# A change to a kernel

A Trainium2 kernel in raw Bass. Each change is traced through the code before it is run; then its result is given, and at the end why.

## The inputs

The reference program's inputs, by name, type and shape:

~~~text
L0_attn_x: float32 [4, 1024, 128]
L0_attn_phazor_init_re: float32 [128]
L0_attn_phazor_init_im: float32 [128]
L0_attn_phazor_angle: float32 [128]
L0_attn_ln_minus_ln_phazor_abs: float32 [128]
L0_attn_last_conv_re: float32 [128]
L0_attn_last_conv_im: float32 [128]
L0_attn_ln_phazor_scale: float32 [128]
L0_ffn_w_gate: float32 [352, 128]
L0_ffn_w_up: float32 [352, 128]
L0_ffn_w_down: float32 [128, 352]
~~~

## The kernel

This version passes the check below. Parts that the changes do not touch are left out, as marked.

~~~python
import math
import concourse.bass as bass
from concourse import mybir
from contextlib import ExitStack
def build(nc, x_in, params_in, w_in, out):
    F32, BF16, I32 = mybir.dt.float32, mybir.dt.bfloat16, mybir.dt.int32
    ALU = mybir.AluOpType
    ACT = mybir.ActivationFunctionType
    X_AXIS = mybir.AxisListType.X
    B, L, D = x_in.shape
    P = 128
    I = w_in.shape[1] - 6 * P
    NCH = 3
    ROWS = [min(P, I - P * c) for c in range(NCH)]
    CUT = [min(P * c, I - P) for c in range(NCH)]
    TWICE = P * (NCH - 1) - CUT[-1]
    BLK = 16
    TG = 4
    PAIR = 2
    GT = TG * P
    HALVES = L // GT
    NG = B * HALVES
    NT = B * L // P
    NP = NT // PAIR
    XB = D // BLK
    HB = I // BLK
    WB = w_in.shape[1] // BLK
    HBP = PAIR * HB
    XBG = TG * XB
    GU = 2 * NCH * P
    FIRST = 4
    TINY = 1e-12
    NUDGE = 1.0 + 2.0 ** -22
    K = 2.0 ** 22
    FLOOR = 1.5 * K
    BEND = 2.0 ** 23 / 12
    BASE = 2.0 ** 24 / 3
    ROUND = 1.5 * 2.0 ** 23
    x_tiles = x_in.rearrange("b (h p j) d -> (b h) p j d", j=TG, p=P)
    out_tiles = out.rearrange("b (h p j) d -> (b h) p j d", j=TG, p=P)
    ctx = ExitStack()
    with ctx:
        def sb(name, shape, dt=F32):
            return ctx.enter_context(nc.sbuf_tensor(name, shape, dt))
        def ps(name, shape):
            return ctx.enter_context(nc.psum_tensor(name, shape, F32))
        def sem(name):
            return ctx.enter_context(nc.semaphore(name))
        x_all = sb("x_all", [P, NT, D])
        par = sb("par", [P, 7])
        w_raw = sb("w_raw", [P, WB * BLK])
        w_q = sb("w_q", [P, WB * BLK])
        w_v = sb("w_v", [P, GU])
        w_sq = sb("w_sq", [P, GU], BF16)
        w_big = sb("w_big", [P, GU], BF16)
        w_amax = sb("w_amax", [P, WB])
        w_scale = sb("w_scale", [P, WB])
        w_inv = sb("w_inv", [P, WB])
        wg_T = sb("wg_T", [P, I])
        wu_T = sb("wu_T", [P, I])
        wd_T = sb("wd_T", [P, NCH, D])
        ident = sb("ident", [P, P])
        plus = sb("plus", [P, P], BF16)
        minus = sb("minus", [P, P], BF16)
        consts = sb("consts", [P, 11])
        above = sb("above", [P, HBP + XBG])
        steps = sb("steps", [P, GT + 1], I32)
        turns = sb("turns", [P, GT + 1])
        whole = sb("whole", [P, GT + 1])
        fold = sb("fold", [P, GT + 1])
        diag = [sb(f"diag{k}", [P, P]) for k in range(3)]
        cos_t = sb("cos_t", [P, GT + 1])
        sin_t = sb("sin_t", [P, GT + 1])
        in_tab = sb("in_tab", [P, 2, GT])
        out_tab = sb("out_tab", [P, 2, GT])
        turned = sb("turned", [P, B, 4])
        vec = sb("vec", [P, 24])
        expo = sb("expo", [P, 1], I32)
        bn = sb("bn", [P, NT, 6])
        apart = sb("apart", [P, NT])
        within = sb("within", [P, NT])
        rstd = sb("rstd", [P, NT])
        shift = sb("shift", [P, NT])
        xn = [sb(f"xn{k}", [P, GT]) for k in range(3)]
        xv = [sb(f"xv{k}", [P, GT]) for k in range(3)]
        xsq = sb("xsq", [P, GT])
        xbig = [sb(f"xbig{k}", [P, GT], BF16) for k in range(2)]
        xt = [sb(f"xt{k}", [P, GT]) for k in range(2)]
        xn_T = [sb(f"xn_T{k}", [P, GT]) for k in range(2)]
        xq_T = [sb(f"xq_T{k}", [P, GT]) for k in range(2)]
        u = [sb(f"u{k}", [P, 2, GT]) for k in range(2)]
        state = [sb(f"state{k}", [P, 2, GT]) for k in range(2)]
        y = [sb(f"y{k}", [P, 2, GT]) for k in range(3)]
        den = [sb(f"den{k}", [P, HBP + XBG]) for k in range(4)]
        inv = [sb(f"inv{k}", [P, HBP + XBG]) for k in range(2)]
        den_x = [sb(f"den_x{g}", [P, XBG]) for g in range(FIRST)]
        inv_x = [sb(f"inv_x{g}", [P, XBG]) for g in range(FIRST)]
        wd_v = sb("wd_v", [P, I])
        wd_sq = sb("wd_sq", [P, I])
        wd_big = sb("wd_big", [P, I], BF16)
        silu = [sb(f"silu{k}", [P, PAIR, I]) for k in range(2)]
        big = [sb(f"big{k}", [P, PAIR, I], BF16) for k in range(2)]
        hn = [sb(f"hn{k}", [P, PAIR, I], BF16) for k in range(3)]
        ht = [sb(f"ht{k}", [P, PAIR, I]) for k in range(2)]
        hsq = sb("hsq", [P, PAIR, I])
        hq = [sb(f"hq{k}", [P, PAIR, I]) for k in range(3)]
        hq_T = [sb(f"hq_T{k}", [P, NCH * P]) for k in range(3)]
        ps_u = ps("ps_u", [P, 2 * PAIR, 512])
        ps_g = ps("ps_g", [P, 512])
        ps_x = ps("ps_x", [P, 512])
        ps_h = ps("ps_h", [P, 512])
        ps_o = ps("ps_o", [P, 512])
        s_par = sem("par_loaded")
        s_w = sem("w_loaded")
        s_x = [sem(f"x_loaded{g}") for g in range(NG)]
        s_const = sem("const_columns")
        s_idz = sem("ident_zeroed")
# ... lines 118 to 151 left out
        s_wT = sem("w_transposed")
        s_wTc = sem("w_T_copied")
        s_wcut = sem("w_overlap_cleared")
        s_bn = sem("moments_ready")
        s_ln = [sem(f"ln_step_{n}") for n in range(2)]
        s_stats = sem("ln_ready")
        s_xn = sem("xn_tiles_ready")
        s_xam = sem("x_amax_ready")
        s_xden = sem("first_x_scales")
        s_xrc = sem("first_x_inverses")
        s_xv = sem("xv_ready")
        s_xsq = sem("x_squared")
        s_xbig = sem("xbig_ready")
        s_xt = sem("xt_ready")
        s_xr = sem("x_rounded")
        s_xq = sem("xq_ready")
        s_xnT = sem("xn_transposed")
        s_xnTc = sem("xn_T_copied")
        s_xqT = sem("xq_transposed")
        s_xqTc = sem("xq_T_copied")
        s_u = sem("u_halves_ready")
        s_scan = [sem(f"scans_done_{n}") for n in ("re", "im")]
        s_y = sem("y_halves_ready")
        s_gate = sem("gate_done")
        s_up = sem("up_done")
        s_silu = sem("silu_done")
        s_h = sem("h_done")
        s_ham = sem("h_amax_ready")
        s_above = sem("h_scales_above_tiny")
        s_den = sem("h_scales_ready")
        s_own = sem("scales_by_vector")
        s_rc = sem("h_inverses_ready")
        s_hv = sem("hv_ready")
        s_big = sem("big_ready")
        s_ht = sem("ht_ready")
        s_hn = sem("hn_ready")
        s_hnp = sem("hn_by_gpsimd")
        s_hsq = sem("h_squared")
        s_hq = sem("hq_ready")
        s_hqe = sem("last_hq_ready")
        s_hT = sem("h_transposed")
        s_hTc = sem("h_T_copied")
        s_down = sem("out_tile_summed")
        s_oc = sem("out_copied")
        s_store = sem("stored")
        block = ctx.enter_context(nc.Block())
        (V_CR, V_CI, V_ANG, V_LND, V_LASTR, V_LASTI, V_SC) = range(7)
        def blocks(ap):
            return ap.rearrange("p (b e) -> p b e", e=BLK)
        def spread(ap):
            return ap.unsqueeze(2).to_broadcast([ap.shape[0], ap.shape[1], BLK])
        def flat(t):
            return t.rearrange("p j n -> p (j n)")
        def col(n):
            return vec[:, n:n + 1]
        def p(n):
            return par[:, n:n + 1]
        theta, decay, gate, neg_gate = col(2), col(10), col(11), col(12)
        first_re, first_im, neg_turn = col(18), col(19), col(20)
        base_c, quarter_c, round_c, unround_c, tiny_c, neg_tiny_c = (consts[:, n:n + 1] for n in range(6))
        def factor_c(n):
            return consts[:, 5 + n:6 + n]
        X_COLS = slice(HBP, HBP + XBG)
        def in_tiles(t):
            return t.rearrange("d (p j) -> d j p", j=TG)
        def slot(q):
            return ps_u[:, q % 2 * PAIR:(q % 2 + 1) * PAIR, :]
        def in_slot(q, j0=0, j1=PAIR):
            return slot(q)[:, j0:j1, 0:I]
        def slot_blocks(q, j0=0, j1=PAIR):
            return in_slot(q, j0, j1).rearrange("p j (b e) -> p j b e", e=BLK)
        def maxima(q):
            return slot(q)[:, 0, I:I + HBP + XBG]
        def sums(n, count):
            return [ps_h[:, k * count:(k + 1) * count] for k in range(5)]
        def decay_row(q, j):
            return slot(q)[:, j, 511:512].to_broadcast([P, GT])
        def h_bank(t):
            return ps_h if t < NT - 1 else slot(NP - 2)[:, 1, :]
        def pair_scales(t, j0=0, j1=PAIR):
            a = t[:, j0 * HB:j1 * HB].rearrange("p (j b) -> p j b", b=HB).unsqueeze(3)
            return a.to_broadcast([P, j1 - j0, HB, BLK])
        def x_scale(g):
            return den_x[g][:, :] if g < FIRST else den[(2 * g - 5) % 4][:, X_COLS]
        def x_inverse(g):
            return inv_x[g][:, :] if g < FIRST else inv[1][:, X_COLS]
        def with_x(q):
            return q % 2 == 1 and FIRST <= (q + 5) // 2 < NG
        def hq_blocks(q, j0=0, j1=PAIR):
            return hq[q % 3][:, j0:j1, :].rearrange("p j (b e) -> p j b e", e=BLK)
        def hn_blocks(q, j0=0, j1=PAIR):
            return hn[q % 3][:, j0:j1, :].rearrange("p j (b e) -> p j b e", e=BLK)
        def w_bank(n):
            return ps_u[:, n, 0:NCH * D]
        def w_cols(n):
            return slice(n * NCH * D, (n + 1) * NCH * D)
        LAST = NP - 1
        CLEFT = 17
        OWN = (0, 1, 2, 3, LAST)
        def n_own(q):
            return sum(1 for k in OWN if k <= q)
        def n_late(q):
            return q + 1 - n_own(q)
        SETTLED = 4
        U_ONCE = (2, 3, 4, 5, 6, 7)
        Y_ONCE = (1, 2, 3, 4, 5, 6)
        def parts(q):
            return ((0, PAIR),) if q < LAST else tuple((j, j + 1) for j in range(PAIR))
        def done(q, n=None):
            return q + 1 if q < LAST else LAST + 1 + (PAIR - 1 if n is None else n)
        BACK = (12, 13, 14,)
        def n_back(q):
            return sum(1 for k in BACK if k <= q)
        def hn_count(q, n=None):
            return done(q, n) - n_back(q)
        def x_part(g, n):
            return ((0, GT // 2), (GT // 2, GT))[n] if g == 0 else (0, GT)
        def x_done(g, n=1):
            return g + 1 + n
        @block.sync
        def _(sp):
            for g in range(NG):
                if g == HALVES:
                    sp.dma_start(w_raw[:, :], w_in[:, :]).then_inc(s_w, 16)
                sp.dma_start(x_all[:, g * TG:(g + 1) * TG, :], x_tiles[g]).then_inc(s_x[g], 16)
            for g in range(NG - 1):
                sp.wait_ge(s_oc, g + 1)
                sp.dma_start(out_tiles[g], x_all[:, g * TG:(g + 1) * TG, :]).then_inc(s_store, 16)
            for n, (j0, j1) in enumerate(((0, 2), (2, 3), (3, 4))):
                sp.wait_ge(s_oc, NG + n + 1)
                sp.dma_start(out_tiles[NG - 1][:, j0:j1, :],
                             x_all[:, (NG - 1) * TG + j0:(NG - 1) * TG + j1, :]).then_inc(s_store, 16)
            sp.wait_ge(s_store, 16 * (NG + 2))
        @block.gpsimd
        def _(pool):
            pool.iota(steps[:, :], pattern=[[1, GT + 1]], base=0, channel_multiplier=0).then_inc(s_iota, 1)
            pool.memset(ident[:, :], 0.0).then_inc(s_idz, 1)
            for c, value in ((base_c, BASE), (quarter_c, math.pi / 2), (round_c, ROUND), (unround_c, -ROUND),
                             (tiny_c, TINY * NUDGE), (neg_tiny_c, -TINY * NUDGE)):
                pool.memset(c, value).then_inc(s_const, 1)
            for n in range(1, 6):
                pool.memset(factor_c(n), 1.0 / math.factorial(n)).then_inc(s_const, 1)
            pool.wait_ge(s_idz, 1)
            pool.affine_select(out=ident[:, :], in_=ident[:, :], compare_op=ALU.not_equal, fill=1.0,
                               base=0, pattern=[[-1, P]], channel_multiplier=1).then_inc(s_ident, 1)
            pool.wait_ge(s_theta, 2)
            pool.wait_ge(s_iota, 1)
            pool.tensor_scalar(turns[:, :], steps[:, :], theta, 0.0, ALU.mult, ALU.add).then_inc(s_turns, 1)
            n_v = [0]
            def v_step(ins):
                n_v[0] += 1
                ins.then_inc(s_vec, 1)
                pool.wait_ge(s_vec, n_v[0])
            LN2_HI = 0.693145751953125
            LN2_LO = math.log(2.0) - LN2_HI
            def decay_rates():
                pool.wait_ge(s_dexp, 1)
                v_step(pool.tensor_tensor(col(3), col(0), p(V_SC), ALU.mult))
                v_step(pool.tensor_scalar(col(4), col(3), 87.0, -87.0, ALU.min, ALU.max))
                v_step(pool.tensor_scalar(col(5), col(4), 1.0 / math.log(2.0), ROUND, ALU.mult, ALU.add))
                v_step(pool.tensor_scalar(col(6), col(5), 1.0, -ROUND, ALU.mult, ALU.add))
                v_step(pool.tensor_scalar(col(7), col(6), LN2_HI, None, ALU.mult))
                v_step(pool.tensor_tensor(col(7), col(7), col(4), ALU.subtract))
                v_step(pool.tensor_scalar(col(8), col(6), LN2_LO, col(7), ALU.mult, ALU.add))
                v_step(pool.tensor_scalar(expo[:, :], col(6), -(2.0 ** 23), 127 * 2.0 ** 23, ALU.mult, ALU.add))
                v_step(pool.tensor_scalar(col(9), col(8), 1.0 / math.factorial(7), 1.0 / math.factorial(6),
                                          ALU.mult, ALU.add))
            def decay_and_gate():
                pool.wait_ge(s_horner, 6)
                v_step(pool.tensor_tensor(decay, col(9), expo[:, :].bitcast(F32), ALU.mult))
                v_step(pool.tensor_scalar(gate, decay, -1.0, 1.0, ALU.mult, ALU.add))
                pool.tensor_scalar(neg_gate, gate, -1.0, None, ALU.mult).then_inc(s_decay, 1)
            def part_turns():
                pool.wait_ge(s_whole, 2)
                pool.tensor_tensor(turns[:, :], turns[:, :], whole[:, :], ALU.subtract).then_inc(s_frac, 1)
            def first_state():
                pool.wait_ge(s_sin, 1)
# ... lines 329 to 347 left out
            def shift_x(g, n=1):
                c0, c1 = x_part(g, n)
                pool.wait_ge(s_xbig, x_done(g, n))
                pool.tensor_tensor(xt[g % 2][:, c0:c1], xbig[g % 2][:, c0:c1], xv[g % 3][:, c0:c1],
                                   ALU.subtract).then_inc(s_xt, 1)
            def shift_back_x(g, n=1):
                c0, c1 = x_part(g, n)
                pool.wait_ge(s_xt, x_done(g, n))
                pool.tensor_tensor(xt[g % 2][:, c0:c1], xbig[g % 2][:, c0:c1], xt[g % 2][:, c0:c1],
                                   ALU.subtract).then_inc(s_xr, 1)
            def scale_x(g, n=1):
                c0, c1 = x_part(g, n)
                pool.wait_ge(s_xr, x_done(g, n))
                pool.tensor_tensor(blocks(xv[g % 3][:, c0:c1]), blocks(xt[g % 2][:, c0:c1]),
                                   spread(x_scale(g)[:, c0 // BLK:c1 // BLK]), ALU.mult).then_inc(s_xq, 1)
            def divide_down():
                pool.wait_ge(s_winv, 1)
                pool.tensor_tensor(blocks(wd_v[:, :]), blocks(w_raw[:, GU:]), spread(w_inv[:, GU // BLK:]),
                                   ALU.mult).then_inc(s_dv, 1)
# ... lines 367 to 410 left out
            def scale_last_h():
                pool.wait_ge(s_hn, hn_count(LAST, 0))
                pool.wait_ge(s_hT, PAIR * (LAST - 2))
                pool.tensor_tensor(hq_blocks(LAST, 0, 1), hn_blocks(LAST, 0, 1), pair_scales(den[LAST % 4], 0, 1),
                                   ALU.mult).then_inc(s_hq, 1)
            def scale_rest_of_last_h():
                pool.wait_ge(s_hn, hn_count(LAST))
                pool.tensor_tensor(hq_blocks(LAST, 1, 2)[:, :, CLEFT:HB, :], hn_blocks(LAST, 1, 2)[:, :, CLEFT:HB, :],
                                   pair_scales(den[LAST % 4], 1, 2)[:, :, CLEFT:HB, :], ALU.mult).then_inc(s_hq, 1)
            def cut_down():
                pool.wait_ge(s_wTc, 3)
                pool.memset(wd_T[0:TWICE, NCH - 1, :], 0.0).then_inc(s_wcut, 1)
            decay_rates()
            part_turns()
# ... lines 425 to 459 left out
            for q in range(SETTLED, NP):
                g = q // 2
                if q % 2 == 0:
                    if g - 1 in Y_ONCE:
                        modulate_both(g - 1)
                    else:
                        modulate(g - 1, 0)
                        modulate(g - 1, 1)
                    if g + 2 < NG:
                        divide_x(g + 2)
                    if g not in U_ONCE:
# ... lines 471 to 474 left out
                else:
                    if g + 2 < NG:
                        shift_x(g + 2)
                        shift_back_x(g + 2)
# ... lines 479 to 483 left out
                    scale_h(q - 1)
                    if g + 2 < NG:
                        scale_x(g + 2)
                    if g + 1 < NG:
                        if g + 1 in U_ONCE:
                            demodulate_both(g + 1)
# ... lines 490 to 494 left out
        def _(act):
# ... lines 496 to 499 left out
            TURN = 2 * math.pi * (1 - 2.0 ** -22)
            def turns_up():
                act.wait_ge(s_const, 11)
                act.wait_ge(s_turns, 1)
                act.activation(whole[:, :], turns[:, :], ACT.Identity, bias=round_c).then_inc(s_whole, 1)
# ... lines 505 to 511 left out
            def whole_turns():
                act.wait_ge(s_whole, 1)
                act.activation(whole[:, :], whole[:, :], ACT.Identity, bias=unround_c).then_inc(s_whole, 1)
            def sine():
                act.wait_ge(s_frac, 1)
                act.activation(sin_t[:, :], turns[:, :], ACT.Sin, scale=TURN).then_inc(s_sin, 1)
            def fold_turns():
                act.wait_ge(s_frac, 1)
                act.activation(fold[:, :], turns[:, :], ACT.Abs).then_inc(s_fold, 1)
            def cosine():
                act.wait_ge(s_fold, 1)
                act.activation(cos_t[:, :], fold[:, :], ACT.Sin, bias=quarter_c, scale=-TURN).then_inc(s_cos, 1)
            def diagonal(n):
                act.wait_ge(s_ident, 1)
                act.mul(diag[n][:, :], ident[:, :], (p(V_CR), p(V_CI))[n]).then_inc(s_diag, 1)
            def neg_diagonal():
                act.wait_ge(s_diag, 1)
                act.mul(diag[2][:, :], diag[0][:, :], -1.0).then_inc(s_diag, 1)
            def copy_in_table(n):
                act.wait_ge(s_tab, n + 1)
                act.copy(in_tab[:, n, :], ps_o[:, :]).then_inc(s_intab, 1)
            def out_table_re():
                act.wait_ge(s_decay, 1)
                act.wait_ge(s_cos, 1)
                act.mul(out_tab[:, 0, :], cos_t[:, 0:GT], gate).then_inc(s_outtab, 1)
            def out_table_im():
                act.wait_ge(s_decay, 1)
                act.wait_ge(s_sin, 1)
                act.mul(out_tab[:, 1, :], sin_t[:, 0:GT], neg_gate).then_inc(s_outtab, 1)
            def last_state(b, n):
                return state[b * HALVES % 2][:, n, GT - 1:GT]
            def turn_im(b):
                act.wait_ge(s_scan[1], b * HALVES + 1)
                if b == 0:
                    act.wait_ge(s_init, 7)
                act.mul(turned[:, b, 2:3], last_state(b, 1), neg_turn).then_inc(s_part, 1)
                act.mul(turned[:, b, 3:4], last_state(b, 1), cos_t[:, GT:GT + 1]).then_inc(s_part, 1)
            def turn_re(b):
                act.wait_ge(s_scan[0], b * HALVES + 1)
                act.wait_ge(s_part, 2 * b + 1)
                act.activation(turned[:, b, 0:1], last_state(b, 0), ACT.Identity, scale=cos_t[:, GT:GT + 1],
                               bias=turned[:, b, 2:3]).then_inc(s_turned, 1)
                act.wait_ge(s_part, 2 * b + 2)
                act.activation(turned[:, b, 1:2], last_state(b, 0), ACT.Identity, scale=sin_t[:, GT:GT + 1],
                               bias=turned[:, b, 3:4]).then_inc(s_turned, 1)
            def decay_column(q, j):
# ... lines 558 to 562 left out
                else:
                    act.wait_ge(s_wT, 1)
                act.copy(slot(q)[:, j, 511:512], decay).then_inc(s_dcol, 1)
            def signed_ident(n):
                act.wait_ge(s_ident, 1)
                act.mul((plus, minus)[n][:, :], ident[:, :], (1.0, -1.0)[n]).then_inc(s_signs, 1)
            def square_w(n):
                act.wait_ge(s_wv, n + 1)
                act.activation(w_sq[:, w_cols(n)], w_v[:, w_cols(n)], ACT.Square,
                               scale=math.sqrt(BEND)).then_inc(s_wsq, 1)
            def big_w(n):
                act.wait_ge(s_wsq, n + 1)
                act.activation(w_big[:, w_cols(n)], w_sq[:, w_cols(n)], ACT.Identity, bias=base_c).then_inc(s_wbig, 1)
            def copy_weight(n):
                src, dst = ((ps_u[:, 3, :], wg_T[:, :]), (ps_h, wu_T[:, :]), (ps_o, flat(wd_T[:, :, :])))[n]
                act.wait_ge(s_wT, n + 1)
                act.copy(dst, src[:, 0:dst.shape[1]]).then_inc(s_wTc, 1)
            def square_down():
                act.wait_ge(s_dv, 1)
                act.activation(wd_sq[:, :], wd_v[:, :], ACT.Square, scale=math.sqrt(BEND)).then_inc(s_dsq, 1)
            def big_down():
                act.wait_ge(s_dsq, 1)
                act.activation(wd_big[:, :], wd_sq[:, :], ACT.Identity, bias=base_c).then_inc(s_dbig, 1)
            def normalise(t):
                g, j = t // TG, t % TG
                act.wait_ge(s_stats, 1 if t < 2 * TG else 2)
                if g >= 3 and j == 0:
                    act.wait_ge(s_xv, x_done(g - 3))
                    act.wait_ge(s_xnT, g - 2)
                    act.wait_ge(s_xam, g - 2)
                act.activation(xn[g % 3][:, j * D:(j + 1) * D], x_all[:, t, :], ACT.Identity,
                               scale=rstd[:, t:t + 1], bias=shift[:, t:t + 1]).then_inc(s_xn, 1)
            def square_x(g, n=1):
# ... lines 596 to 607 left out
            def copy_xnT(g):
                act.wait_ge(s_xnT, g + 1)
                if g >= 2:
                    act.wait_ge(s_u, 2 * (g - 1))
                act.copy(in_tiles(xn_T[g % 2][:, :]), ps_x[:, :].rearrange("d (j p) -> d j p", j=TG)).then_inc(s_xnTc, 1)
            def copy_xqT(g, n=1):
                c0, c1 = x_part(g, n)
                act.wait_ge(s_xqT, x_done(g, n))
                if g >= 2:
                    act.wait_ge(s_up, TG * (g - 1))
                act.copy(xq_T[g % 2][:, c0:c1], ps_x[:, c0:c1]).then_inc(s_xqTc, 1)
            def silu_tile(t):
                q, j = t // PAIR, t % PAIR
                act.wait_ge(s_gate, t + 1)
                if q >= 2 and j == 0:
                    act.wait_ge(s_h, q - 1)
                act.activation(silu[q % 2][:, j, :], ps_g[:, 0:I], ACT.Silu).then_inc(s_silu, 1)
            def copy_hT(t):
                act.wait_ge(s_hT, t + 1)
                if t >= 3:
                    act.wait_ge(s_down, t - 2)
                act.copy(hq_T[t % 3][:, :], h_bank(t)[:, 0:NCH * P]).then_inc(s_hTc, 1)
            def square_h(q):
                act.wait_ge(s_hv, done(q))
                if n_back(q) > 1:
                    act.wait_ge(s_big, BACK[n_back(q) - 2] + 1)
                act.activation(hsq[:, :, :], in_slot(q), ACT.Square, scale=math.sqrt(BEND)).then_inc(s_hsq, 1)
            def big_h(q, n=0):
                j0, j1 = parts(q)[n]
                if q >= 2:
                    if q - 2 in BACK:
                        act.wait_ge(s_hnp, n_back(q - 2))
                    else:
                        act.wait_ge(s_hn, hn_count(q - 2))
                if q in BACK:
                    act.wait_ge(s_hsq, n_back(q))
                    act.activation(big[q % 2][:, :, :], hsq[:, :, :], ACT.Identity, bias=base_c).then_inc(s_big, 1)
                    return
                act.wait_ge(s_hv, done(q, n))
                act.activation(big[q % 2][:, j0:j1, :], in_slot(q, j0, j1), ACT.Abs, scale=K).then_inc(s_big, 1)
            def scales_above(q):
                n = HBP + (XBG if with_x(q) else 0)
                act.wait_ge(s_ham, q + 1)
                if with_x(q):
                    act.wait_ge(s_xam, (q + 5) // 2 + 1)
                if n_late(q) > 1:
                    act.wait_ge(s_den, n_late(q) - 1)
                act.activation(above[:, 0:n], maxima(q)[:, 0:n], ACT.Relu, scale=NUDGE / 6,
                               bias=neg_tiny_c).then_inc(s_above, 1)
            def scales(q):
                n = HBP + (XBG if with_x(q) else 0)
                act.wait_ge(s_above, n_late(q))
                act.wait_ge(s_hq, q - 3)
                if with_x(q):
                    act.wait_ge(s_xq, x_done((q + 5) // 2 - 2))
                act.activation(den[q % 4][:, 0:n], above[:, 0:n], ACT.Identity, bias=tiny_c).then_inc(s_den, 1)
            def copy_tile_out(t, bank):
                act.wait_ge(s_down, t + 1)
                act.copy(x_all[:, t, :], bank[:, 0:D]).then_inc(s_oc, 1)
            def copy_out(g):
                act.wait_ge(s_down, TG * (g + 1))
                act.copy(flat(x_all[:, g * TG:(g + 1) * TG, :]), ps_o[:, :]).then_inc(s_oc, 1)
            signed_ident(0)
            signed_ident(1)
            turns_up()
            whole_turns()
            horner(5)
            horner(4)
            horner(3)
            horner(2)
            horner(1)
            horner(0)
            diagonal(0)
            diagonal(1)
            neg_diagonal()
            normalise(0)
            normalise(1)
            normalise(2)
            normalise(3)
            sine()
            fold_turns()
            cosine()
            normalise(4)
            normalise(5)
            square_w(0)
            big_w(0)
            square_w(1)
            big_w(1)
            square_x(0, 0)
            big_x(0, 0)
            square_x(0, 1)
            big_x(0, 1)
            normalise(6)
            normalise(7)
            copy_in_table(0)
            copy_weight(0)
            copy_xqT(0, 0)
            copy_weight(1)
            for q in range(2):
                for j in range(PAIR):
                    decay_column(q, j)
            silu_tile(0)
            silu_tile(1)
            copy_xqT(0, 1)
            square_x(1)
            big_x(1)
            silu_tile(2)
            copy_in_table(1)
            silu_tile(3)
            copy_xnT(0)
            big_h(0)
            square_down()
            big_down()
            copy_xqT(1)
            out_table_re()
            out_table_im()
            silu_tile(4)
            normalise(8)
            normalise(9)
            normalise(10)
            normalise(11)
            silu_tile(5)
            copy_xnT(1)
            normalise(12)
            normalise(13)
            normalise(14)
            normalise(15)
            big_h(1)
            square_x(2)
            big_x(2)
            copy_weight(2)
            silu_tile(6)
            copy_hT(0)
            silu_tile(7)
            copy_hT(1)
            turn_im(0)
            turn_re(0)
            copy_xqT(2)
            big_h(2)
            normalise(16)
            normalise(17)
            normalise(18)
            normalise(19)
            silu_tile(8)
            copy_hT(2)
            square_x(3)
            big_x(3)
            silu_tile(9)
            copy_hT(3)
            copy_xnT(2)
            normalise(20)
            normalise(21)
            big_h(3)
            normalise(22)
            normalise(23)
            for q in range(SETTLED, NP):
                g = q // 2
                if q < LAST:
                    silu_tile(2 * q + 2)
                copy_hT(2 * q - 4)
                if q % 2 == 0:
                    copy_out(g - 2)
                    if g % HALVES:
                        turn_im(g // HALVES)
                        turn_re(g // HALVES)
                    silu_tile(2 * q + 3)
                    copy_hT(2 * q - 3)
                    scales_above(q)
                    scales(q)
                    if g + 1 < NG:
                        copy_xqT(g + 1)
                    if g + 2 < NG:
                        square_x(g + 2)
                        big_x(g + 2)
                else:
                    if g + 4 < NG:
                        normalise((g + 4) * TG)
                        normalise((g + 4) * TG + 1)
                    if q < LAST:
                        silu_tile(2 * q + 3)
                    copy_hT(2 * q - 3)
                    if g + 4 < NG:
                        normalise((g + 4) * TG + 2)
                    if q < LAST:
                        scales_above(q)
                        scales(q)
                    if g + 1 < NG:
                        copy_xnT(g + 1)
                    if g + 4 < NG:
                        normalise((g + 4) * TG + 3)
                    if q == LAST:
                        copy_out(NG - 2)
                        copy_hT(NT - 4)
                if q in BACK:
                    square_h(q)
                if q < LAST:
                    big_h(q)
            big_h(LAST, 0)
            big_h(LAST, 1)
            copy_hT(NT - 3)
            copy_tile_out(NT - 4, ps_o)
            copy_tile_out(NT - 3, slot(LAST - 1)[:, 0, :])
            copy_hT(NT - 2)
            copy_hT(NT - 1)
            copy_tile_out(NT - 2, ps_x)
            copy_tile_out(NT - 1, ps_g)
        @block.tensor
        def _(pe):
            pe.wait_ge(s_ident, 1)
            def warm(bank, n):
                for _n in range(n):
                    pe.transpose(bank[:, 0:P], ident[:, :], ident[:, :])
            def place_w(n):
                pe.wait_ge(s_wv, n + 1)
                pe.matmul(w_bank(n), ident[:, :], w_v[:, w_cols(n)], start=True, stop=False)
            def round_w(n):
                pe.wait_ge(s_signs, 2)
                pe.wait_ge(s_wbig, n + 1)
                pe.matmul(w_bank(n), plus[:, :], w_big[:, w_cols(n)], start=False, stop=False)
                pe.matmul(w_bank(n), minus[:, :], w_big[:, w_cols(n)], start=False, stop=True).then_inc(s_wr, 1)
            def place_down():
                pe.wait_ge(s_dv, 1)
                pe.wait_ge(s_intab, 2)
                pe.matmul(ps_o[:, 0:I], ident[:, :], wd_v[:, :], start=True, stop=False)
            def round_down():
                pe.wait_ge(s_dbig, 1)
                pe.matmul(ps_o[:, 0:I], plus[:, :], wd_big[:, :], start=False, stop=False)
                pe.matmul(ps_o[:, 0:I], minus[:, :], wd_big[:, :], start=False, stop=True).then_inc(s_dr, 1)
            def turn_weight(n):
                if n < 2:
                    pe.wait_ge(s_wq, n + 1)
                else:
                    pe.wait_ge(s_dq, 1)
                for c in range(NCH):
                    if n < 2:
                        dst = (ps_u[:, 3, :], ps_h)[n]
                        w = w_q[0:ROWS[c], (n * NCH + c) * D:(n * NCH + c + 1) * D]
                        m = pe.transpose(dst[:, c * P:c * P + ROWS[c]], w, ident[0:ROWS[c], 0:ROWS[c]])
                    else:
                        w = w_q[:, 2 * NCH * D + CUT[c]:2 * NCH * D + CUT[c] + P]
                        m = pe.transpose(ps_o[:, c * P:(c + 1) * P], w, ident[:, :])
                m.then_inc(s_wT, 1)
            def turn_xn(g):
                pe.wait_ge(s_xn, TG * (g + 1))
                pe.wait_ge(s_xqTc, x_done(g))
                for j in range(TG):
                    m = pe.transpose(ps_x[:, j * P:(j + 1) * P], xn[g % 3][:, j * D:(j + 1) * D], ident[:, :])
                m.then_inc(s_xnT, 1)
            def turn_xq(g, n=1):
                c0, c1 = x_part(g, n)
                pe.wait_ge(s_xq, x_done(g, n))
                if g > 0:
                    pe.wait_ge(s_xnTc, g)
                for c in range(c0, c1, P):
                    m = pe.transpose(ps_x[:, c:c + P], xv[g % 3][:, c:c + P], ident[:, :])
                m.then_inc(s_xqT, 1)
            def x_cols(t):
                return xq_T[t // TG % 2][:, t % TG * P:(t % TG + 1) * P]
            def wait_for_xq(t):
                if t % TG == 0:
                    pe.wait_ge(s_xqTc, x_done(t // TG, 0 if t == 0 else 1))
                elif t == PAIR:
                    pe.wait_ge(s_xqTc, x_done(0))
            def gate_tile(t):
                if t == 0:
                    pe.wait_ge(s_wTc, 1)
                wait_for_xq(t)
                if t > 0:
                    pe.wait_ge(s_silu, t)
                pe.matmul(ps_g[:, 0:I], x_cols(t), wg_T[:, :], start=True, stop=True).then_inc(s_gate, 1)
            def up_tile(t):
                q, j = t // PAIR, t % PAIR
                if t == 0:
                    pe.wait_ge(s_wTc, 2)
                wait_for_xq(t)
                if t < 2 * PAIR:
                    pe.wait_ge(s_dcol, t + 1)
                if q >= 2 and j == 0:
                    if q - 2 in BACK:
                        pe.wait_ge(s_ht, done(q - 2))
                    else:
                        pe.wait_ge(s_hn, hn_count(q - 2))
                pe.matmul(slot(q)[:, j, 0:I], x_cols(t), wu_T[:, :], start=True, stop=True).then_inc(s_up, 1)
            def in_table(n):
                (d0, d1) = ((diag[0], diag[1]), (diag[1], diag[2]))[n]
                if n == 0:
                    pe.wait_ge(s_diag, 3)
                    pe.wait_ge(s_sin, 1)
                    pe.wait_ge(s_cos, 1)
                else:
                    pe.wait_ge(s_intab, 1)
                pe.matmul(ps_o[:, :], d0[:, :], cos_t[:, 0:GT], start=True, stop=False)
                pe.matmul(ps_o[:, :], d1[:, :], sin_t[:, 0:GT], start=False, stop=True).then_inc(s_tab, 1)
            def turn_h(t):
                q, j = t // PAIR, t % PAIR
                if t == 0:
                    pe.wait_ge(s_stats, 2)
                if t == NT - 1:
                    pe.wait_ge(s_hqe, 1)
                    pe.wait_ge(s_hq, NP + 1)
                elif j == 0:
                    pe.wait_ge(s_hq, q + 1)
                if 0 < t < NT - 1:
                    pe.wait_ge(s_hTc, t)
                for c in range(NCH):
                    m = pe.transpose(h_bank(t)[:, c * P:(c + 1) * P], hq[q % 3][:, j, CUT[c]:CUT[c] + P], ident[:, :])
                m.then_inc(s_hT, 1)
            def place(t):
                if t < NT - 3:
                    return ps_o[:, t % TG * P:(t % TG + 1) * P]
                return (slot(LAST - 1)[:, 0, 0:D], ps_x[:, 0:D], ps_g[:, 0:D])[t - (NT - 3)]
            def sum_parts(t):
                g, j = t // TG, t % TG
                if t == 0:
                    pe.wait_ge(s_wTc, 3)
                if j == 0:
                    pe.wait_ge(s_y, 2 * (g + 1))
                    if t > 0:
                        pe.wait_ge(s_oc, g)
                if t == NT - 3:
                    pe.wait_ge(s_y, 2 * NG)
                    pe.wait_ge(s_ht, LAST)
                if t == NT - 2:
                    pe.wait_ge(s_y, 2 * NG)
                    pe.wait_ge(s_xnTc, NG)
                if t == NT - 1:
                    pe.wait_ge(s_y, 2 * NG)
                    pe.wait_ge(s_silu, NT)
                o = place(t)
                pe.matmul(o, ident[:, :], x_all[:, t, :], start=True, stop=False)
                pe.matmul(o, in_tiles(y[g % 3][:, 0, :])[:, j, :], ident[:, :], start=False, stop=False,
                          is_transpose=True)
                pe.matmul(o, in_tiles(y[g % 3][:, 1, :])[:, j, :], ident[:, :], start=False, stop=False,
                          is_transpose=True)
            def sum_down(t):
                pe.wait_ge(s_hTc, t + 1)
                if t == 0:
                    pe.wait_ge(s_wcut, 1)
                for c in range(NCH):
                    m = pe.matmul(place(t), hq_T[t % 3][:, c * P:(c + 1) * P], wd_T[:, c, :],
                                  start=False, stop=(c == NCH - 1))
                m.then_inc(s_down, 1)
            warm(ps_o, 16)
            place_w(0)
            place_w(1)
            in_table(0)
            round_w(0)
            round_w(1)
            turn_weight(0)
            turn_xq(0, 0)
            turn_weight(1)
            gate_tile(0)
            up_tile(0)
            gate_tile(1)
            turn_xq(0, 1)
            up_tile(1)
            gate_tile(2)
            in_table(1)
            turn_xn(0)
            for q in range(NP):
                a, b = 2 * q - 4, 2 * q - 3
                if q < LAST:
                    gate_tile(2 * q + 3)
                else:
                    sum_parts(NT - 2)
                    sum_parts(NT - 1)
                if q >= 2:
                    turn_h(b)
                if q >= 4 and q % 2 == 0 and q // 2 + 1 < NG:
                    turn_xq(q // 2 + 1)
                if q < LAST:
                    up_tile(2 * q + 2)
                    up_tile(2 * q + 3)
                if q in (0, 2):
                    turn_xq(q // 2 + 1)
                if q + 1 < LAST and (q < SETTLED or q % 2 == 1):
                    gate_tile(2 * q + 4)
                if q >= 2:
                    sum_parts(a)
                    sum_down(a)
                    sum_parts(b)
                    sum_down(b)
                if q % 2 == 0 and q // 2 + 1 < NG:
                    turn_xn(q // 2 + 1)
                if q >= SETTLED and q % 2 == 0 and q + 1 < LAST:
                    gate_tile(2 * q + 4)
                if q >= 1:
                    turn_h(2 * q - 2)
                if q == 0:
                    place_down()
                    round_down()
                if q == 1:
                    turn_weight(2)
            sum_parts(NT - 4)
            turn_h(NT - 3)
            sum_parts(NT - 3)
            sum_down(NT - 4)
            sum_down(NT - 3)
            turn_h(NT - 2)
            turn_h(NT - 1)
            sum_down(NT - 2)
            sum_down(NT - 1)
        @block.vector
        def _(dve):
            def angle_rates():
                dve.wait_ge(s_par, 16)
                dve.tensor_tensor(col(1), p(V_ANG), p(V_SC), ALU.mult).then_inc(s_theta, 1)
            def turn_rates():
                dve.wait_ge(s_theta, 1)
                dve.tensor_scalar(theta, col(1), 1.0 / (2 * math.pi), None, ALU.mult).then_inc(s_theta, 1)
            def moments(t):
                if t % TG == 0:
                    dve.wait_ge(s_x[t // TG], 16)
                dve.bn_stats(bn[:, t, :], x_all[:, t, :]).then_inc(s_bn, 1)
            SPLIT = 2 * TG
            TILES = (slice(0, SPLIT), slice(SPLIT, NT))
            n_ln = [0, 0]
            def ln_step(n, ins):
                n_ln[n] += 1
                ins.then_inc(s_ln[n], 1)
            def of_stats(n, before):
                if before > 0:
                    dve.wait_ge(s_ln[n], before)
                return TILES[n], *sums(n, TILES[n].stop - TILES[n].start)
            def sum_means(n):
                dve.wait_ge(s_bn, TILES[n].stop)
                if n == 1:
                    dve.wait_ge(s_wTc, 2)
                ts, means, rests, gaps, var, part = of_stats(n, 0)
                ln_step(n, dve.tensor_reduce(means, bn[:, ts, 1:5:3], X_AXIS, ALU.add))
            def sum_rests(n):
                ts, means, rests, gaps, var, part = of_stats(n, 0)
                ln_step(n, dve.tensor_reduce(rests, bn[:, ts, 2:6:3], X_AXIS, ALU.add))
            def mean_gaps(n):
                ts, means, rests, gaps, var, part = of_stats(n, 1)
                ln_step(n, dve.scalar_tensor_tensor(gaps, means, 0.5, bn[:, ts, 1], ALU.mult, ALU.subtract))
            def mean_gaps_again(n):
                ts, means, rests, gaps, var, part = of_stats(n, 1)
                ln_step(n, dve.scalar_tensor_tensor(apart[:, ts], means, 0.5, bn[:, ts, 1], ALU.mult, ALU.subtract))
            def var_within(n):
                ts, means, rests, gaps, var, part = of_stats(n, 2)
                ln_step(n, dve.tensor_scalar(within[:, ts], rests, 1.0 / D, 1e-5, ALU.mult, ALU.add))
            def var_apart(n):
                ts, means, rests, gaps, var, part = of_stats(n, 4)
                ln_step(n, dve.tensor_tensor(gaps, gaps, apart[:, ts], ALU.mult))
            def variance(n):
                ts, means, rests, gaps, var, part = of_stats(n, 6)
                ln_step(n, dve.tensor_tensor(var, gaps, within[:, ts], ALU.add))
            def first_guess(n):
                ts, means, rests, gaps, var, part = of_stats(n, 7)
                ln_step(n, dve.tensor_scalar(rstd[:, ts].bitcast(I32), var.bitcast(I32), -0.5, float(0x5f3759df),
                                             ALU.mult, ALU.add))
            def newton_a(n, k):
                ts, means, rests, gaps, var, part = of_stats(n, 8 + 3 * k)
                ln_step(n, dve.tensor_tensor(part, var, rstd[:, ts], ALU.mult))
            def newton_b(n, k):
                ts, means, rests, gaps, var, part = of_stats(n, 9 + 3 * k)
                ln_step(n, dve.scalar_tensor_tensor(part, part, -0.5, rstd[:, ts], ALU.mult, ALU.mult))
            def newton_c(n, k):
                ts, means, rests, gaps, var, part = of_stats(n, 10 + 3 * k)
                ln_step(n, dve.scalar_tensor_tensor(rstd[:, ts], part, 1.5, rstd[:, ts], ALU.add, ALU.mult))
            def shifts(n):
                ts, means, rests, gaps, var, part = of_stats(n, 17)
                dve.scalar_tensor_tensor(shift[:, ts], means, -0.5, rstd[:, ts], ALU.mult,
                                         ALU.mult).then_inc(s_stats, 1)
            def w_maxima():
                dve.wait_ge(s_w, 16)
                dve.tensor_reduce(w_amax[:, :], blocks(w_raw[:, :]), X_AXIS, ALU.max,
                                  apply_absolute_value=True).then_inc(s_wstep, 1)
            def w_scales_up():
                dve.wait_ge(s_wstep, 1)
                dve.tensor_scalar(w_inv[:, :], w_amax[:, :], NUDGE / 6, TINY, ALU.mult, ALU.max).then_inc(s_wstep, 1)
            def w_scales():
                dve.wait_ge(s_wstep, 1)
                dve.tensor_scalar(w_scale[:, :], w_amax[:, :], 1.0 / 6 / NUDGE, TINY / NUDGE, ALU.mult,
                                  ALU.max).then_inc(s_wstep, 1)
            def w_inverses():
                dve.wait_ge(s_wstep, 2)
                dve.reciprocal(w_inv[:, :], w_inv[:, :]).then_inc(s_winv, 1)
            def divide_w(n):
                dve.wait_ge(s_winv, 1)
                dve.tensor_tensor(blocks(w_v[:, w_cols(n)]), blocks(w_raw[:, w_cols(n)]),
                                  spread(w_inv[:, n * NCH * XB:(n + 1) * NCH * XB]), ALU.mult).then_inc(s_wv, 1)
            def scale_w(n):
                dve.wait_ge(s_wr, n + 1)
                dve.tensor_tensor(blocks(w_q[:, w_cols(n)]), blocks(w_bank(n)),
                                  spread(w_scale[:, n * NCH * XB:(n + 1) * NCH * XB]), ALU.mult).then_inc(s_wq, 1)
            def scale_down():
                dve.wait_ge(s_dr, 1)
                dve.tensor_tensor(blocks(w_q[:, GU:]), blocks(ps_o[:, 0:I]), spread(w_scale[:, GU // BLK:]),
                                  ALU.mult).then_inc(s_dq, 1)
            def x_amax(g, dst):
                dve.wait_ge(s_xn, TG * (g + 1))
                dve.tensor_reduce(dst, blocks(xn[g % 3][:, :]), X_AXIS, ALU.max,
                                  apply_absolute_value=True).then_inc(s_xam, 1)
            def first_x_place(g):
                return maxima(max(g - 1, 1))[:, X_COLS]
            def first_x_amax(g):
                x_amax(g, first_x_place(g))
            def first_x_scales(g):
                dve.wait_ge(s_xam, g + 1)
                dve.tensor_scalar(den_x[g][:, :], first_x_place(g), NUDGE / 6, TINY * NUDGE, ALU.mult,
                                  ALU.max).then_inc(s_xden, 1)
            def first_x_inverses(g):
                dve.wait_ge(s_xden, g + 1)
                dve.reciprocal(inv_x[g][:, :], den_x[g][:, :]).then_inc(s_xrc, 1)
            def pair_x_amax(q):
                x_amax((q + 5) // 2, maxima(q)[:, X_COLS])
            def product(q):
                dve.wait_ge(s_silu, PAIR * (q + 1))
                dve.wait_ge(s_up, PAIR * (q + 1))
                dve.tensor_tensor(in_slot(q), silu[q % 2][:, :, :], in_slot(q), ALU.mult).then_inc(s_h, 1)
            def amax_h(q):
                dve.wait_ge(s_h, q + 1)
                dve.tensor_reduce(maxima(q)[:, 0:HBP].rearrange("p (j b) -> p j b", b=HB), slot_blocks(q),
                                  X_AXIS, ALU.max, apply_absolute_value=True).then_inc(s_ham, 1)
            def scales(q):
                n = HBP + (XBG if with_x(q) else 0)
# ... lines 1126 to 1141 left out
            def divide_h(q, n=0):
                j0, j1 = parts(q)[n]
                dve.wait_ge(s_rc, q + 1)
                dve.tensor_tensor(slot_blocks(q, j0, j1), slot_blocks(q, j0, j1),
                                  pair_scales(inv[q % 2], j0, j1), ALU.mult).then_inc(s_hv, 1)
# ... lines 1147 to 1164 left out
            def scale_last_h():
                dve.wait_ge(s_hn, hn_count(LAST))
                dve.wait_ge(s_hT, PAIR * (LAST - 2))
                dve.tensor_tensor(hq_blocks(LAST, 1, 2)[:, :, 0:CLEFT, :], hn_blocks(LAST, 1, 2)[:, :, 0:CLEFT, :],
                                  pair_scales(den[LAST % 4], 1, 2)[:, :, 0:CLEFT, :], ALU.mult).then_inc(s_hqe, 1)
# ... lines 1170 to 1220 left out
            for q in range(SETTLED):
# ... lines 1222 to 1238 left out
                if q == 0:
                    statistics(1)
                if q == 1 or q == 2:
                    scan(g, q, 0)
                if q % 2 == 1:
                    scan(g, q, 1)
            for q in range(SETTLED, NP):
# ... lines 1246 to 1253 left out
                if q % 2 == 0:
                    scan(g, q, 0)
                if q % 2 == 1 and q < LAST or q == LAST - 1:
                    scan(g, q, 1)
                if q in OWN:
# ... lines 1259 to 1266 left out
def kernel(L0_attn_x, L0_attn_phazor_init_re, L0_attn_phazor_init_im, L0_attn_phazor_angle,
# ... lines 1268 to 1277 left out
    def chunks(w):
        rows, d = w.shape
        n = -(-rows // 128)
        padded = np.zeros((n * 128, d), w.dtype)
        padded[:rows] = w
        return padded.reshape(n, 128, d).transpose(1, 0, 2).reshape(128, n * d)
    weights = np.ascontiguousarray(np.concatenate(
        [chunks(np.asarray(L0_ffn_w_gate)), chunks(np.asarray(L0_ffn_w_up)), np.asarray(L0_ffn_w_down)], axis=1))
    nc = bacc.Bacc("TRN2", target_bir_lowering=False, num_devices=1)
    F32 = mybir.dt.float32
    ins = {"x_in": x, "params_in": params, "w_in": weights}
    aps = [nc.dram_tensor(name, a.shape, F32, kind="ExternalInput").ap() for name, a in ins.items()]
    o = nc.dram_tensor("out", x.shape, F32, kind="ExternalOutput").ap()
# ... lines 1291 to 1294 left out
~~~

## The check

Each version is built for the chip and then run in the instruction-level simulator with its race detector on. The run must end, and the outputs must be finite and agree with the reference within bounds. A version can fail by a data race, a semaphore race, a deadlock, NaN or inf, wrong values, a read of memory that it has not written, or a refusal by the build. The simulator fills memory that was never written with NaN and refuses most reads of bytes that still belong to an earlier tile.

## Change 1, to the kernel above

~~~diff
--- before.py
+++ after.py
@@ -62,6 +62,7 @@
         ident = sb("ident", [P, P])
         plus = sb("plus", [P, P], BF16)
         minus = sb("minus", [P, P], BF16)
+        nil = sb("nil", [P, GT], BF16)
         consts = sb("consts", [P, 11])
         above = sb("above", [P, HBP + XBG])
         steps = sb("steps", [P, GT + 1], I32)
@@ -191,6 +192,9 @@
         s_hqe = sem("last_hq_ready")
         s_hT = sem("h_transposed")
         s_hTc = sem("h_T_copied")
+        s_nil = sem("nil_ready")
+        s_open = sem("out_bank_opened")
+        s_seed = sem("out_bank_has_x")
         s_down = sem("out_tile_summed")
         s_oc = sem("out_copied")
         s_store = sem("stored")
@@ -286,6 +290,7 @@
         def _(pool):
             pool.iota(steps[:, :], pattern=[[1, GT + 1]], base=0, channel_multiplier=0).then_inc(s_iota, 1)
             pool.memset(ident[:, :], 0.0).then_inc(s_idz, 1)
+            pool.memset(nil[:, :], 0.0).then_inc(s_nil, 1)
             for c, value in ((base_c, BASE), (quarter_c, math.pi / 2), (round_c, ROUND), (unround_c, -ROUND),
                              (tiny_c, TINY * NUDGE), (neg_tiny_c, -TINY * NUDGE)):
                 pool.memset(c, value).then_inc(s_const, 1)
@@ -664,6 +669,10 @@
             def copy_tile_out(t, bank):
                 act.wait_ge(s_down, t + 1)
                 act.copy(x_all[:, t, :], bank[:, 0:D]).then_inc(s_oc, 1)
+            def seed_out(g):
+                act.wait_ge(s_open, g + 1)
+                n = 1 if g == NG - 1 else TG
+                act.copy(ps_o[:, 0:n * D], flat(x_all[:, g * TG:g * TG + n, :])).then_inc(s_seed, 1)
             def copy_out(g):
                 act.wait_ge(s_down, TG * (g + 1))
                 act.copy(flat(x_all[:, g * TG:(g + 1) * TG, :]), ps_o[:, :]).then_inc(s_oc, 1)
@@ -740,6 +749,7 @@
             copy_hT(0)
             silu_tile(7)
             copy_hT(1)
+            seed_out(0)
             turn_im(0)
             turn_re(0)
             copy_xqT(2)
@@ -767,6 +777,7 @@
                 copy_hT(2 * q - 4)
                 if q % 2 == 0:
                     copy_out(g - 2)
+                    seed_out(g - 1)
                     if g % HALVES:
                         turn_im(g // HALVES)
                         turn_re(g // HALVES)
@@ -797,6 +808,7 @@
                         normalise((g + 4) * TG + 3)
                     if q == LAST:
                         copy_out(NG - 2)
+                        seed_out(NG - 1)
                         copy_hT(NT - 4)
                 if q in BACK:
                     square_h(q)
@@ -916,14 +928,18 @@
                 if t < NT - 3:
                     return ps_o[:, t % TG * P:(t % TG + 1) * P]
                 return (slot(LAST - 1)[:, 0, 0:D], ps_x[:, 0:D], ps_g[:, 0:D])[t - (NT - 3)]
+            def open_out(g):
+                pe.wait_ge(s_nil, 1)
+                if g == 0:
+                    pe.wait_ge(s_wTc, 3)
+                else:
+                    pe.wait_ge(s_oc, g)
+                pe.matmul(ps_o[:, :], plus[:, :], nil[:, :], start=True, stop=False).then_inc(s_open, 1)
             def sum_parts(t):
                 g, j = t // TG, t % TG
-                if t == 0:
-                    pe.wait_ge(s_wTc, 3)
                 if j == 0:
                     pe.wait_ge(s_y, 2 * (g + 1))
-                    if t > 0:
-                        pe.wait_ge(s_oc, g)
+                    pe.wait_ge(s_seed, g + 1)
                 if t == NT - 3:
                     pe.wait_ge(s_y, 2 * NG)
                     pe.wait_ge(s_ht, LAST)
@@ -934,7 +950,8 @@
                     pe.wait_ge(s_y, 2 * NG)
                     pe.wait_ge(s_silu, NT)
                 o = place(t)
-                pe.matmul(o, ident[:, :], x_all[:, t, :], start=True, stop=False)
+                if t >= NT - 3:
+                    pe.matmul(o, ident[:, :], x_all[:, t, :], start=True, stop=False)
                 pe.matmul(o, in_tiles(y[g % 3][:, 0, :])[:, j, :], ident[:, :], start=False, stop=False,
                           is_transpose=True)
                 pe.matmul(o, in_tiles(y[g % 3][:, 1, :])[:, j, :], ident[:, :], start=False, stop=False,
@@ -945,7 +962,7 @@
                     pe.wait_ge(s_wcut, 1)
                 for c in range(NCH):
                     m = pe.matmul(place(t), hq_T[t % 3][:, c * P:(c + 1) * P], wd_T[:, c, :],
-                                  start=False, stop=(c == NCH - 1))
+                                  start=False, stop=(c == NCH - 1 and (t >= NT - 4 or t % TG == TG - 1)))
                 m.then_inc(s_down, 1)
             warm(ps_o, 16)
             place_w(0)
@@ -983,6 +1000,8 @@
                 if q + 1 < LAST and (q < SETTLED or q % 2 == 1):
                     gate_tile(2 * q + 4)
                 if q >= 2:
+                    if a % TG == 0:
+                        open_out(a // TG)
                     sum_parts(a)
                     sum_down(a)
                     sum_parts(b)
@@ -998,6 +1017,7 @@
                     round_down()
                 if q == 1:
                     turn_weight(2)
+            open_out(NG - 1)
             sum_parts(NT - 4)
             turn_h(NT - 3)
             sum_parts(NT - 3)
~~~

### Trace

1. The diff in order.
   - `nil`: a new SBUF buffer, [P, GT] BF16, 1 KiB per partition.
   - `s_nil`, `s_open`, `s_seed`: three new semaphores.
   - GpSimd: `pool.memset(nil[:, :], 0.0)` with an increment of `s_nil`.
   - ScalarE: `seed_out(g)` waits on `s_open`, writes `ps_o` from `x_all`, increments `s_seed`. It is called after `copy_hT(1)`, after each `copy_out(g - 2)`, and after `copy_out(NG - 2)`.
   - TensorE: `open_out(g)` waits on `s_nil` and on `s_wTc` or `s_oc`, writes all 512 columns of `ps_o` with `start=True`, increments `s_open`.
   - `sum_parts`: loses its `s_wTc` and `s_oc` waits, gains `s_seed`, and keeps the identity matmul only for `t >= NT - 3`.
   - `sum_down`: `stop` changes.
   - The PE loop calls `open_out(a // TG)` when `a % TG == 0`, and `open_out(NG - 1)` after the loop.

2. Operands. `plus` and `nil` are both BF16, the moving operand is [P, 512], and the output is 512 fp32 columns, exactly one bank. `seed_out` is a ScalarE fp32 write to PSUM from SBUF, which is a 4-byte dtype. `nil` is written by `pool.memset(nil...)` before `open_out` passes `pe.wait_ge(s_nil, 1)`. `plus` is written by `signed_ident(0)`, and PE already waited on `pe.wait_ge(s_signs, 2)` in `round_w(0)`. All are legal and written.

3. Does the seed survive the accumulation? The Trainium skill's PSUM page says ScalarE writes do not change the written bits, and that a matmul without the first flag adds where the bit is set. `open_out` uses `start=True` over columns 0 to 511, so the bits are set on every column of `ps_o`. `seed_out` then replaces zeros with x, and the two transposes plus the down matmuls carry `start=False`. No later `start=True` hits `ps_o` in that group, since the identity matmul now runs only for `t >= NT - 3`, whose `place(t)` is another bank. The arithmetic gives x plus the sums.

4. Removed waits. `s_wTc >= 3` and `s_oc >= g` moved into `open_out(g)`, which PE issues ahead of `sum_parts` of the same group. `s_seed >= g + 1` follows `s_open >= g + 1`, so the moved waits still cover the bank. `seed_out(g)` reads `x_all` group g before `copy_out(g)` on the same engine; `copy_out` waits for `s_down`, which depends on the seed. No race appears here.

5. The new edge is two-way between ACT and PE: ACT stops at `act.wait_ge(s_open, g + 1)` until PE reaches `open_out(g)`. Does anything PE must do before `open_out(g)` need ACT work placed after `seed_out(g)`? First trip, g = 0: `open_out(0)` runs when a = 2q - 4 = 0, so q = 2.

6. PE at q = 2, in program order before `open_out(0)`:
   - `gate_tile(7)`, needing `s_silu` 7;
   - `turn_h(1)`;
   - `up_tile(6)`, `up_tile(7)`;
   - `if q in (0, 2): turn_xq(q // 2 + 1)`, which is `turn_xq(2)`;
   - `if q + 1 < LAST and (q < SETTLED or q % 2 == 1): gate_tile(2 * q + 4)`, which is `gate_tile(8)`, because 2 < SETTLED = 4. BACK names pair 14, so LAST is well above 3.
   
   Only after these come `if q >= 2:` and `open_out(0)`.

7. Waits in `gate_tile(8)`. `wait_for_xq(8)`: 8 % TG is 0, so `pe.wait_ge(s_xqTc, x_done(8 // 4, 1))`. `x_done(2, 1)` returns 2 + 1 + 1 = 4. It also waits `s_silu >= 8`. So PE needs four increments of `s_xqTc`.

8. Who increments `s_xqTc`? `copy_xqT` on ACT, once per call. The printed ACT program calls, in order, `copy_xqT(0, 0)` (1), `copy_xqT(0, 1)` (2), `copy_xqT(1)` (3), and later `copy_xqT(2)` (4). Where is the fourth relative to the seed? The list reads `silu_tile(7)`, `copy_hT(1)`, `seed_out(0)`, `turn_im(0)`, `turn_re(0)`, `copy_xqT(2)`. So only 3 increments exist when ACT reaches `seed_out(0)`.

9. Could either engine pass its wait? ACT's queue is strict FIFO by the skill's TensorE page, and the wait `act.wait_ge(s_open, 1)` stands ahead of `copy_xqT(2)` in its stream. On TensorE the same page lets only weight loads move ahead and keeps matmuls in program order; an explicit wait in PE's stream also holds what follows. The only increment of `s_open` is on the `open_out` matmul. The cycle is: `seed_out(0)` waits for `open_out(0)`, `open_out(0)` stands behind `gate_tile(8)`, `gate_tile(8)` waits for `s_xqTc` 4, and that comes from `copy_xqT(2)` behind `seed_out(0)`.

10. Could another, unprinted, increment of `s_xqTc` break it? Left-out ACT lines 496 to 499, 505 to 511, 558 to 562 and 596 to 607 lie before `signed_ident(0)`, and the call list that follows is fully printed. In the passing version the wait for 4 is met exactly by `copy_xqT(2)`, consistent with the count. Before the change, ACT between `copy_hT(1)` and `copy_xqT(2)` needed only `s_scan`, `s_init` and `s_part`, none of which hangs on PE's `gate_tile(8)`; so the cycle is new.

11. Remaining trips. At q = 4, `open_out(1)` has before it `gate_tile(11)`, `turn_h(5)`, `turn_xq(3)`, `up_tile(10)`, `up_tile(11)`; `gate_tile(12)` comes after the sums there. `gate_tile(11)` needs `silu_tile(10)`, and `turn_h(5)` needs `copy_hT(4)`; both precede `seed_out(1)` on ACT. That trip has no cycle. At the end `open_out(NG - 1)` follows `turn_h(NT - 4)`, which needs `copy_hT(NT - 5)`, issued before `seed_out(NG - 1)`. Only the early trip, where `gate_tile(8)` is placed ahead of the sums, is trapped.

12. Weighing. The bit arithmetic, the moved waits and the operands all hold. The circular wait of steps 6 to 9 depends on no timing: every schedule reaches `seed_out(0)` on ACT and `gate_tile(8)` on PE, and neither can go on. No output tile is summed before it. The forecast is a deadlock.

Verdict before the run: it deadlocks (chance of passing: 3 in 100).

### Result

The version deadlocked.

~~~text
DeadlockException: Deadlock detected!
simulate(): machine quiescent with 13 timeline(s) still parked — deadlock:
  Core 0: ACT waits for PE, PE waits for ACT.
  Core 0: ACT is stuck at I-518 (TensorCopy, kernel.py:675): out_bank_opened (Sem191) is 0 and must be >= 1. PE I-1109 (Matmult, kernel.py:937) would add 1, but comes 3 instructions after I-1105, where PE is stuck; 7 more instructions would add to it.
  Core 0: PE is stuck at I-1105 (EventSemaphore, just before kernel.py:889): xq_T_copied (Sem166) is 3 and must be >= 4. ACT I-530 (TensorCopy, kernel.py:623) would add 1, but comes 8 instructions after I-518, where ACT is stuck; 5 more instructions would add to it.
  Core 0: DVE is stuck at I-1855 (TensorScal
~~~

## Trying a fix

Step 9 has this cycle: I-518 is `seed_out(0)` and I-1109 `open_out(0)`; I-1105 is `gate_tile(8)`'s wait for count 4, from I-530, `copy_xqT(2)`. The seed must follow that copy. The loop's seed likewise moves behind ACT work likely feeding `up_tile`'s `s_hn`. The DVE line is cut.

~~~diff
--- before.py
+++ after.py
@@ -750,8 +750,8 @@
             silu_tile(7)
             copy_hT(1)
-            seed_out(0)
             turn_im(0)
             turn_re(0)
             copy_xqT(2)
+            seed_out(0)
             big_h(2)
             normalise(16)
@@ -778,5 +778,4 @@
                 if q % 2 == 0:
                     copy_out(g - 2)
-                    seed_out(g - 1)
                     if g % HALVES:
                         turn_im(g // HALVES)
@@ -788,4 +787,5 @@
                     if g + 1 < NG:
                         copy_xqT(g + 1)
+                    seed_out(g - 1)
                     if g + 2 < NG:
                         square_x(g + 2)
~~~

`copy_xqT(2)` needs only `turn_xq(2)`, which PE issues ahead of `gate_tile(8)`, so `open_out(0)` becomes reachable. In the loop, the copies and scales now ahead of the seed need no sum of group g - 1. Each seed is still called once, in order, and adds no space. The main risks are an unprinted wait and a fault of the seeded accumulation that the deadlock hid; both look small. Chance of passing: 85 in 100.

The patched version passed the check.

The run confirms that the patched version finishes with values in bounds; no chip ran it. The patch cures the fault, but the loop move adds order: it rested on a guess at left-out lines, and no run tested it alone. "needs only `turn_xq(2)`" is false: `copy_xqT(2)` also waits for `s_up` 4, supplied earlier by `up_tile(3)`.

## Why change 1 failed

The rule comes from the code and the message: a wait in an engine's stream holds all its later instructions, so the half of a handshake that waits for the other may not stand ahead of an increment that the other half's stream needs first. In the first kernel ACT had no wait on PE's opening of the output bank before `copy_xqT(2)`. A chip would likely hang too (not run): the Trainium skill's hang page lists an unsatisfiable set of semaphore waits as a cause.

The trace in hindsight. The forecast was right, and steps 6 to 9 decided it.

Step 10's remark that the `s_scan`, `s_init` and `s_part` waits do not hang on `gate_tile(8)` rested partly on left-out lines such as `scan`; the first kernel's pass supports it. Steps 3 and 4 were open when the run stopped at the first group. The patched version keeps the seed values, the moved waits and the later openings, and so settles them for the simulator; it says nothing about a chip.

Step 11 does not follow the `s_hn` wait of `up_tile(10)` into the left-out DVE lines. The patched version moves the loop's seed, so its run does not test that trip in the order that step 11 traced.

To carry over. When a change adds a two-way handshake between two in-order engine streams, list for the first trip every wait standing ahead of each half, and check that its increment does not depend, directly or through a third engine, on anything issued behind the other half; a loop with a prologue order different from its steady state needs that trip checked separately.
